# A change to a kernel

A Trainium2 kernel in raw Bass. Each change is traced through the code before it is run; then its result is given, and at the end why.

## The inputs

From the reference program:

~~~python
kernel_name = 'mk_prb_d1_jaxref_r8_77c25b'
~~~

The reference program's inputs, by name, type and shape:

~~~text
L0_attn_source: float32 [32, 256, 128]
L0_attn_Wq: float32 [16, 128, 64]
L0_attn_bq: float32 [16, 64]
L0_attn_Wk: float32 [16, 128, 64]
L0_attn_bk: float32 [16, 64]
L0_attn_Wv: float32 [16, 128, 64]
L0_attn_bv: float32 [16, 64]
L0_attn_Wc: float32 [1024, 128]
L0_attn_bc: float32 [128]
L0_ffn_gate_w: float32 [8, 128]
L0_ffn_gate_b: float32 [8]
L0_ffn_w1: float32 [8, 256, 128]
L0_ffn_b1: float32 [8, 256]
L0_ffn_w3: float32 [8, 256, 128]
L0_ffn_b3: float32 [8, 256]
L0_ffn_w2: float32 [8, 128, 128]
L0_ffn_b2: float32 [8, 128]
L0_ffn_sw1: float32 [256, 128]
L0_ffn_sb1: float32 [256]
L0_ffn_sw3: float32 [256, 128]
L0_ffn_sb3: float32 [256]
L0_ffn_sw2: float32 [128, 128]
L0_ffn_sb2: float32 [128]
~~~

## The kernel

This version passes the check below. Parts that the changes do not touch are left out, as marked.

~~~python
from contextlib import ExitStack
import numpy as np
import concourse.bass as bass
from concourse import mybir
ALU = mybir.AluOpType
ACT = mybir.ActivationFunctionType
AX = mybir.AxisListType
F32 = mybir.dt.float32
F32R = mybir.dt.float32r
I32 = mybir.dt.int32
U32 = mybir.dt.uint32
P = 128
# ... lines 13 to 21 left out
GROUP = 4
# ... lines 23 to 67 left out
def build(nc, source, Wq, bq, Wk, bk, Wv, bv, Wc, bc, gate_w, gate_b, w1, b1, w3, b3, w2, b2,
# ... lines 69 to 72 left out
    TILES = B * KT
    TOKENS = TILES * P
    GROUPS = TILES // GROUP
# ... lines 76 to 86 left out
    STATS_FIRST = 3
    STATS_PARTS = [slice(0, 2 * GROUP * STATS_FIRST), slice(2 * GROUP * STATS_FIRST, TILES)]
    SMALL, CONSTS = 7, 7
    RT_CHOSEN, RT_COUNTED, RT_STEPS = 25, 37, 52
    x_rows = source.rearrange("b l d -> (b l) d")
# ... lines 92 to 98 left out
    with ctx:
# ... lines 100 to 103 left out
        def sem(name):
            return ctx.enter_context(nc.semaphore(name))
# ... lines 106 to 109 left out
        before = sb("before", [P, P], F32R)
# ... lines 111 to 128 left out
        xs = sb("xs", [P, XS, 2 * GROUP, P])
        stats = sb("stats", [P, XS, 2 * GROUP, 6])
        moments = sb("moments", [P, TILES, 2])
        rstd = sb("rstd", [P, TILES])
        xg = sb("xg", [P, 2, GROUP, P])
        xnT = [sb(f"xnT{part}", [P, 2, GROUP * P], F32R) for part in range(2)]
# ... lines 135 to 160 left out
        qk = sb("qk", [P, 2, 2, L])
        masked_s = sb("masked_s", [P, 2, 2, SW])
        probs = sb("probs", [P, 2, 2, SW])
        neg_max = sb("neg_max", [P, 2, 2, KT])
        denom = sb("denom", [P, 2, KT, 2])
        rdenom = sb("rdenom", [P, 2, KT, 2])
        vb = sb("vb", [P, KT, 2 * P])
        vs = sb("vs", [P, 2, KT, P])
        headsT = sb("headsT", [P, 2, L])
        slot = sb("slot", [P, R_PER_SEQ, 2], I32)
        xu = sb("xu", [P, 2, P])
        xuT = [sb(f"xuT{part}", [P, 2, P], F32R) for part in range(2)]
        hb = sb("hb", [P, 4 * P])
        hgl = sb("hgl", [P, 2, 2 * P])
        gmin = sb("gmin", [P, 2, P])
        lclip = sb("lclip", [P, 2, P])
        th = sb("th", [P, 2, P])
        tg = sb("tg", [P, 2, P])
        act_a = sb("act_a", [P, 2, P])
        aT = sb("aT", [P, 2, P])
        yu = sb("yu", [P, 2, P])
        p_qk, p_v, p_s0, p_s1, p_o, p_acc, p_h, p_t = [ps(n) for n in
            ("p_qk", "p_v", "p_s0", "p_s1", "p_o", "p_acc", "p_h", "p_t")]
        p_s = [p_s0, p_s1]
        zeroed = sem("zeroed")
        zeroed_dve = sem("zeroed_dve")
        consts = sem("consts")
        bias_raw_in = sem("bias_raw_in")
        bias_hi = sem("bias_hi")
        bias_lo = sem("bias_lo")
        bias_in = sem("bias_in")
        bias_ordered = sem("bias_ordered")
        bias_in_dram = sem("bias_in_dram")
        b13_in = [sem(f"b13_in_{name}") for name in ("shared", "routed")]
        small_in = sem("small_in")
        raw_qkv_in = sem("raw_qkv_in")
        raw_13_in = [sem(f"raw_13_in{i}") for i in range(2)]
        raw_w2_in = sem("raw_w2_in")
        first_raw_in = sem("first_raw_in")
        wT_done = sem("wT_done")
        w2T_done = sem("w2T_done")
        gate_hi = sem("gate_hi")
        w2T_ready = sem("w2T_ready")
        wT_hi = sem("wT_hi")
        wT_lo = sem("wT_lo")
        qkv_hi = sem("qkv_hi")
        weights_ready = sem("weights_ready")
        sum_init = sem("sum_init")
        slots_init = sem("slots_init")
        xs_in = [sem(f"xs_in{i}") for i in range(XS)]
        stats_done = sem("stats_done")
        moments_done = sem("moments_done")
        std_done = sem("std_done")
        rstd_done = sem("rstd_done")
        xg_in = [sem(f"xg_in{i}") for i in range(2)]
        xn_done = sem("xn_done")
        xn_stored = [sem(f"xn_stored{i}") for i in range(2)]
        xnT_done = sem("xnT_done")
        xnT_hi = sem("xnT_hi")
        xnT_lo = sem("xnT_lo")
        xnT_stored = [sem(f"xnT_stored{i}") for i in range(2)]
        gate_done = sem("gate_done")
        logits_ready = sem("logits_ready")
        rt = sem("rt")
        gate_sub = sem("gate_sub")
        gate_exp = sem("gate_exp")
        counted = sem("counted")
        scattered = [sem(f"scattered{h}") for h in range(HALVES)]
        slots_in = [sem(f"slots_in{h}") for h in range(HALVES)]
        first_xT = sem("first_xT")
        xT_in = [sem(f"xT_in{i}") for i in range(2)]
        qk_proj = sem("qk_proj")
        qk_ready = sem("qk_ready")
        scores_done = sem("scores_done")
        masked = sem("masked")
        probs_ready = sem("probs_ready")
        rdenom_done = sem("rdenom_done")
        v_proj = sem("v_proj")
        v_biased = sem("v_biased")
        v_scaled = sem("v_scaled")
        av_done = sem("av_done")
        heads_ready = sem("heads_ready")
        wc_done = sem("wc_done")
        y_ready = sem("y_ready")
        added = sem("added")
        slot_ready = sem("slot_ready")
        xu_in = [sem(f"xu_in{i}") for i in range(2)]
        xuT_done = sem("xuT_done")
        xuT_hi = sem("xuT_hi")
        xuT_lo = sem("xuT_lo")
        h_done = sem("h_done")
        h_biased = sem("h_biased")
        hgl_done = sem("hgl_done")
        g_ready = sem("g_ready")
        l_ready = sem("l_ready")
        tanh_done = sem("tanh_done")
        tg_done = sem("tg_done")
        a_ready = sem("a_ready")
        aT_done = sem("aT_done")
        aT_ready = sem("aT_ready")
        yu_done = sem("yu_done")
        yu_ready = sem("yu_ready")
        out_stored = sem("out_stored")
        waits_apart = sem("waits_apart")
        def apart(eng):
            eng.sem_inc(waits_apart, 1)
        def unit(b, s):
            return Unit(b, s, B)
        def group_at(b, s, late):
            if not is_int(b):
                return None
            k = STEPS * b + s - late
            g = k // 2 + 1
            return g if k >= 0 and k % 2 == 0 and g < GROUPS else None
        def half_at(b, s, late):
            if not is_int(b):
                return None
            for h in range(HALVES):
                if STEPS * b + s == 2 * (GROUPS // HALVES * (h + 1) - 2) + 3 + late:
                    return h
            return None
        def w13_raw(e):
            return raw[:, 3 if e == E else 2 + e % 2, 0:4 * P].rearrange("p (w u d) -> p w u d", w=2, u=2)
        w2_raw = raw[:, 0, :].rearrange("p (e f) -> p e f", e=E)
        sw2_raw, gate_raw = raw_first[:, 0, :], raw_first[0:E, 1, :]
        def stats_at(b, s):
            k = STEPS * b + s if is_int(b) else 0
            return STATS_FIRST + k // 2 if k % 2 and k // 2 < GROUPS // 2 - STATS_FIRST else None
        w13_steps = (3, 4, 6, 11, 12, 14, 19, 20)
        def w13_at(b, s):
            return w13_steps.index(STEPS * b + s) if is_int(b) and STEPS * b + s in w13_steps else None
# ... lines 292 to 297 stand in the diff
                for par in range(2):
                    sequence(i, par)
            with eng.Fori(FIRST_R // 2 + 1, END_R // 2) as i:
                for par in range(2):
                    sequence(i, par)
            for i in range(END_R // 2, B // 2):
                for par in range(2):
# ... lines 305 to 310 stand in the diff
                sp.dma_start(raw13[w * NE + E:w * NE + NE, :], shared.rearrange("(a f) -> a f", a=1)).then_inc(bias_raw_in, 16)
            sp.dma_start(raw2[0:E, :], b2).then_inc(bias_raw_in, 16)
            sp.dma_start(raw2[E:NE, :], sb2.rearrange("(a f) -> a f", a=1)).then_inc(bias_raw_in, 16)
            for i, w in enumerate((Wq, Wk, Wv)):
                sp.dma_start(raw[:, i, :].rearrange("p (h k) -> p h k", h=H), w.rearrange("h d k -> d h k")).then_inc(raw_qkv_in, 16)
            def load_w13(e):
                for w, (routed, shared) in enumerate(((w1, sw1), (w3, sw3))):
                    src = routed[e] if e < E else shared
                    sp.dma_start(w13_raw(e)[:, w], src.rearrange("(u p) d -> p u d", p=P)).then_inc(raw_13_in[1 if e == E else e % 2], 16)
            load_w13(E)
            sp.dma_start(sw2_raw, sw2).then_inc(first_raw_in, 16)
            sp.dma_start(gate_raw, gate_w).then_inc(first_raw_in, 16)
            sp.dma_start(wc[:, :, :], Wc.rearrange("(c p) n -> p c n", p=P)).then_inc(small_in, 16)
            for j, bias in enumerate((bq, bk)):
                sp.dma_start(bqk[:, j, :], bias.rearrange("(c u) k -> (u k) c", u=2), allow_slow_non_contiguous=True).then_inc(small_in, 16)
            sp.dma_start(gate_bb[:, :], gate_b.rearrange("(a e) -> a e", a=1).to_broadcast([P, E])).then_inc(small_in, 16)
# ... lines 327 to 335 stand in the diff
                sp.dma_start(bias_dram[:, w, :], bias13[w * NE:(w + 1) * NE, :]).then_inc(bias_in_dram, 16)
            def spread_bias(e0, e1):
                src = bias_dram[e0:e1].rearrange("e w f -> (e w f)").rearrange("(a n) -> a n", a=1)
                sp.dma_start(b13[:, e0 * 4 * P:e1 * 4 * P], src.to_broadcast([P, (e1 - e0) * 4 * P])).then_inc(b13_in[e0 == 0], 16)
            sp.wait_ge(zeroed, 1)
            sp.wait_ge(bias_hi, 1)
            sp.wait_ge(bias_lo, 1)
            for part, row in enumerate((0, 32)):
                sp.dma_start(b2r[row:row + 1, :].bitcast(F32).rearrange("p (e d) -> p e d", e=NE), bias2[1 + part][:, :].bitcast(F32)).then_inc(bias_in, 16)
            sp.wait_ge(bias_in_dram, 32)
            spread_bias(E, NE)
            sp.wait_ge(zeroed_dve, 1)
            sp.dma_start(xn_dram[TOKENS:TOKENS + P, :], zeros[:, :]).then_inc(sum_init, 16)
            sp.dma_start(sum_dram[TOKENS:TOKENS + P, :], zeros[:, :]).then_inc(sum_init, 16)
            def store_xn(g):
                sp.wait_ge(xn_done, g + 1)
                sp.dma_start(xn_dram[g * GROUP * P:(g + 1) * GROUP * P].rearrange("(t p) d -> p t d", p=P), xg[:, g % 2]).then_inc(xn_stored[g % 2], 16)
            def store_xnT(g):
                sp.wait_ge(xnT_lo, g + 1)
                for part in range(2):
                    n = GROUP // KT
                    dst = xnT_dram[g * n:(g + 1) * n].rearrange("s p (a l) -> p s a l", a=2)[:, :, part]
                    sp.dma_start(dst, xnT[part][:, g % 2].bitcast(F32).rearrange("p (s l) -> p s l", l=L)).then_inc(xnT_stored[g % 2], 16)
            def load_seq(b, par):
                sp.dma_start(xT[par][:, :, :].bitcast(F32).rearrange("p a l -> p (a l)"),
                             xnT_dram[bass.ds(b, 1)].rearrange("s p n -> (s p) n")).then_inc(xT_in[par], 16)
            def copy_out(lo, hi):
                def rows(t):
                    return t[lo:hi].rearrange("(a r) d -> a (r d)", a=P)
                sp.dma_start(rows(out_rows), rows(sum_dram)).then_inc(out_stored, 16)
            def load_slots(h):
                sp.wait_ge(scattered[h], 16 * 2 * HT)
                sp.dma_start(slots[:, h * RT:(h + 1) * RT, :].rearrange("p j c -> p (j c)"),
                             slots_dram[h].rearrange("(p j) c -> p (j c)", p=P)).then_inc(slots_in[h], 16)
            sp.wait_ge(weights_ready, 2)
            load_w13(0)
            sp.dma_start(w2_raw, w2.rearrange("e d f -> d e f")).then_inc(raw_w2_in, 16)
            sp.wait_ge(wT_done, 1)
            load_w13(1)
            store_xn(0)
            store_xnT(0)
            def init_sum(k):
                lo, hi = k * TOKENS // 4, (k + 1) * TOKENS // 4
                sp.dma_start(sum_dram[lo:hi].rearrange("(a r) d -> a (r d)", a=P), x_rows[lo:hi].rearrange("(a r) d -> a (r d)", a=P)).then_inc(sum_init, 16)
            for b in range(FIRST_R):
                for s in range(STEPS):
                    g = group_at(b, s, 0)
                    if g is not None:
                        if g + 1 < GROUPS:
                            sp.wait_ge(xnT_done, g)
                            sp.wait_ge(xn_stored[(g - 1) % 2], 16 * ((g - 1) // 2 + 1))
                            load_x(g + 1)
                        store_xn(g)
                    g = group_at(b, s, 1)
                    if g is not None:
                        store_xnT(g)
                    if STEPS * b + s in range(6, 10):
                        init_sum(STEPS * b + s - 6)
                    if STEPS * b + s == 16:
                        spread_bias(0, E)
                    e = w13_at(b, s)
                    if e is not None and e + 2 < E:
                        sp.wait_ge(wT_done, e + 2)
                        load_w13(e + 2)
                    h = half_at(b, s, SCATTERS_LATE + SCATTER_STEPS)
                    if h is not None:
                        load_slots(h)
                sp.wait_ge(v_proj, PAIRS // 2 * (b + 1))
                g = (b + 2) // (GROUP // KT)
                sp.wait_ge(xnT_stored[g % 2], 32 * (g // 2 + 1))
                load_seq(b + 2, b % 2)
            def reload(i0, i1):
                with sp.Fori(i0, i1) as i:
                    for par in range(2):
                        sp.wait_ge(v_proj, PAIRS // 2 * (2 * i + par + 1))
                        apart(sp)
                        load_seq(2 * i + par + 2, par)
            last = RT - 1
            done_in = FIRST_R + last // R_PER_SEQ
            need = max(add_index_of_tile(done_in, last % R_PER_SEQ), add_index_of_seq(HALF_SEQS - 1)) + 1
            reload(FIRST_R // 2, FIRST_R // 2 + 1)
            load_slots(HALVES - 1)
            reload(FIRST_R // 2 + 1, done_in // 2 + 1)
            sp.wait_ge(added, 16 * need)
            copy_out(0, TOKENS // HALVES)
            reload(done_in // 2 + 1, B // 2 - 1)
            sp.wait_ge(added, 16 * (add_index_of_seq(END_R - 1) + 1))
            copy_out(TOKENS // HALVES, END_R * L)
            sp.wait_ge(added, 16 * (add_index_of_seq(B - 1) + 1))
            copy_out(END_R * L, TOKENS)
            sp.wait_ge(out_stored, 48)
        @block.gpsimd
        def _(pool):
            pool.memset(b2r[:, :].bitcast(F32), 0.0).then_inc(zeroed, 1)
            pool.memset(ident[:, :], 0.0).then_inc(zeroed, 1)
            pool.memset(mask[:, :], 0.0).then_inc(zeroed, 1)
            pool.memset(before_f[:, :], 1.0).then_inc(zeroed, 1)
            pool.wait_ge(zeroed, 4)
            pool.affine_select(out=ident[:, :], in_=ident[:, :], compare_op=ALU.not_equal, fill=1.0, base=0,
                               pattern=[[-1, P]], channel_multiplier=1).then_inc(consts, 1)
            pool.affine_select(out=mask[:, 0:P], in_=mask[:, 0:P], compare_op=ALU.is_ge, fill=MASKED, base=0,
                               pattern=[[1, P]], channel_multiplier=-1).then_inc(consts, 1)
            pool.affine_select(out=before_f[:, :], in_=before_f[:, :], compare_op=ALU.is_ge, fill=0.0,
                               base=-1, pattern=[[1, P]], channel_multiplier=-1).then_inc(consts, 1)
            pool.iota(token_no[:, :], [[P, TILES]], base=0, channel_multiplier=1).then_inc(consts, 1)
            pool.iota(tile_no[:, :], [[1, RT]], base=0, channel_multiplier=0,
                      allow_small_or_imprecise_dtypes=True).then_inc(consts, 1)
            empty = slots[:, 0:RT, :]
            pool.iota(empty[:, :, 0], [[0, RT]], base=TOKENS, channel_multiplier=1).then_inc(consts, 1)
            pool.memset(empty[:, :, 1], 0).then_inc(consts, 1)
# ... lines 446 to 459 stand in the diff
                    pool.wait_ge(rt, RT_STEPS * (h + 1))
                late = max(part - first, 0)
                n0 = (part - late) * SCATTERS + late * SCATTERS // 2
                n1 = n0 + (SCATTERS // 2 if part >= first else SCATTERS)
                for n in range(n0, min(n1, 2 * HT)):
                    c, t = divmod(n, HT)
                    pool.indirect_dma_start(
                        out=slots_dram[h][:, :], out_offset=bass.IndirectOffsetOnAxis(ap=slot_row[:, h, c, t:t + 1], axis=0),
                        in_=pairs[:, h, c, t, :], in_offset=None).then_inc(scattered[h], 16)
            def gather(u):
                if is_int(u.r) and u.r in (0, RT):
                    pool.wait_ge(slots_in[u.r // RT], 16)
                if not is_int(u.r) and u.j == 0:
                    pool.wait_ge(slots_in[HALVES - 1], 16)
                if not is_int(u.r) or u.r >= R_PER_SEQ:
                    pool.wait_ge(added, 16 * (add_index_of_tile(u.b - 1, u.j) + 1))
                pool.tensor_copy(slot[:, u.j, :], slots[:, bass.ds(u.r, 1), :].rearrange("p a c -> p (a c)")).then_inc(slot_ready, 1)
                if not is_int(u.r) or u.r >= 2:
                    pool.wait_ge(xuT_done, u.r - 1)
                    apart(pool)
                pool.wait_ge(slot_ready, u.r + 1)
                apart(pool)
                pool.indirect_dma_start(out=xu[:, u.j % 2, :], out_offset=None, in_=xn_dram[:, :],
                                        in_offset=bass.IndirectOffsetOnAxis(ap=slot[:, u.j, 0:1].bitcast(U32), axis=0)).then_inc(xu_in[u.j % 2], 16)
            def before_add(n):
                if is_int(n) and n == 0:
                    pool.wait_ge(sum_init, 16 * 6)
                else:
                    pool.wait_ge(added, 16 * n)
                    apart(pool)
            def add_tile(u):
                pool.wait_ge(yu_ready, u.r + 1)
                apart(pool)
                before_add(add_index_of_tile(u.b, u.j))
                pool.indirect_dma_start(out=sum_dram[:, :], out_offset=bass.IndirectOffsetOnAxis(ap=slot[:, u.j, 0:1].bitcast(U32), axis=0),
                                        in_=yu[:, u.q, :], in_offset=None, compute_op=ALU.add).then_inc(added, 16)
            def add_seq(b, par):
                pool.wait_ge(y_ready, b + 1)
                apart(pool)
                before_add(add_index_of_seq(b))
                pool.dma_start(sum_dram[bass.ds(b * L, L)].rearrange("(t p) d -> p t d", p=P), yout[par][:, :, :],
                               accum_op=ALU.add).then_inc(added, 16)
            def sequence(i, par):
                b = 2 * i + par
# ... lines 504 to 510 stand in the diff
                    u = unit(b, s - 3)
                    if u.routed:
                        add_tile(u)
                    if s == 3 and not (is_int(b) and b == 0):
                        add_seq(b - 1, 1 - par)
                    for part in range(2 * SCATTER_STEPS):
# ... lines 517 to 523 stand in the diff
        def _(act):
            def load_stats(g):
                if g >= XS:
                    act.wait_ge(stats_done, g - XS + 1)
                act.dma_start(xs[:, g % XS], x_rows[g * 2 * GROUP * P:(g + 1) * 2 * GROUP * P].rearrange("(t p) d -> p t d", p=P)).then_inc(xs_in[g % XS], 16)
            def split_w13(e, bank):
                act.wait_ge(wT_done, 1 if e == E else e + 2)
                for w in range(2):
                    ins = act.activation(w13[0][:, (4 * e + 2 * w) * P:(4 * e + 2 * w + 2) * P].rearrange("p (two j) -> p two j", two=2),
                                         bank[:, 2 * P * w:2 * P * (w + 1)].rearrange("p (j two) -> p two j", two=2), ACT.Copy)
                ins.then_inc(wT_hi, 1)
            def halve_w2(e, n, bank, k):
                act.wait_ge(w2T_done, k)
                act.activation(w2T[:, e * P:(e + n) * P], bank[:, 0:n * P], ACT.Copy, scale=0.5).then_inc(w2T_ready, 1)
            def take_root(part):
                act.wait_ge(moments_done, part + 1)
                cols = STATS_PARTS[part]
                act.activation(rstd[:, cols], rstd[:, cols], ACT.Sqrt).then_inc(std_done, 1)
            for g in range(XS + STATS_FIRST):
                load_stats(g)
            take_root(0)
            act.wait_ge(raw_qkv_in, 48)
            for i in range(3):
                act.activation(wqkv[0][:, i, :], raw[:, i, :], ACT.Copy).then_inc(qkv_hi, 1)
            split_w13(E, p_s[0])
            halve_w2(E, 1, p_h, 1)
            act.activation(gateT[0][:, :], p_h[:, P:P + E], ACT.Copy).then_inc(gate_hi, 1)
            def split_xnT(g):
                act.wait_ge(xnT_done, g + 1)
                if g >= 2:
                    act.wait_ge(xnT_stored[g % 2], 32 * (g // 2))
                act.activation(xnT[0][:, g % 2, :], p_t[:, :], ACT.Copy).then_inc(xnT_hi, 1)
            def copy_logits(g):
                act.wait_ge(gate_done, g + 1)
                act.activation(logits[:, g * GROUP:(g + 1) * GROUP, :].rearrange("p t e -> p (t e)"), p_t[:, 0:GROUP * E],
                               ACT.Copy).then_inc(logits_ready, 1)
            def qk_evac(b, p):
                act.wait_ge(qk_proj, PAIRS * b + p + 1)
                for j in range(2):
                    ins = act.activation(qk[:, p % 2, j, :], p_qk[:, j * L:(j + 1) * L], ACT.Identity, bias=bqk[:, j, p:p + 1])
                ins.then_inc(qk_ready, 1)
            def exps(b, p, hh):
                if hh == 0 and not (is_int(b) and b == 0 and p < 2):
                    act.wait_ge(av_done, PAIRS * b + p - 1)
                act.wait_ge(masked, 2 * (PAIRS * b + p) + hh + 1)
                for kt in range(KT):
                    cols = slice(QOFF[kt], QOFF[kt] + QCOLS[kt])
                    ins = act.activation(probs[:, p % 2, hh, cols], masked_s[:, p % 2, hh, cols], ACT.Exp,
                                         bias=neg_max[:, p % 2, hh, kt:kt + 1], scale=-1.0,
                                         accum_out=denom[:, p % 2, kt, hh:hh + 1])
                ins.then_inc(probs_ready, 1)
            def heads_evac(b, p):
                act.wait_ge(av_done, PAIRS * b + p + 1)
# ... lines 577 to 614 left out
                    if s + 1 < STEPS and u.routed:
                        split_xu(u)
                    if unit(b, s - 2).routed:
                        weigh(unit(b, s - 2))
                    g = group_at(b, s, 1)
                    if g is not None:
                        split_xnT(g)
                    g = group_at(b, s, 2)
                    if g is not None:
                        copy_logits(g)
                    g = stats_at(b, s)
                    if g is not None and g + XS < GROUPS // 2:
                        load_stats(g + XS)
                    if g == GROUPS // 2 - 1:
                        take_root(1)
                    h = half_at(b, s, 2)
                    if h is not None:
                        act.wait_ge(gate_sub, h + 1)
                        act.activation(score[:, :, :], score[:, :, :], ACT.Exp).then_inc(gate_exp, 1)
            split_xnT(0)
            act.wait_ge(xnT_hi, 1)
            for par in range(2):
                act.activation(xT[par][:, 0, :], xnT[0][:, 0, par * L:(par + 1) * L].bitcast(F32), ACT.Copy).then_inc(first_xT, 1)
            act.wait_ge(small_in, 16 * SMALL)
            qk_evac(0, 0)
            copy_logits(0)
            main_loop(act, sequence)
            heads_evac(B - 1, PAIRS - 1)
        @block.tensor
        def _(pe):
            def three(dst, stat, mov, start, stop, **kw):
                pe.matmul(dst, stat[0], mov[0], start=start, stop=False, **kw)
                pe.matmul(dst, stat[1], mov[0], start=False, stop=False, **kw)
                return pe.matmul(dst, stat[0], mov[1], start=False, stop=stop, **kw)
            def turn_w13(e, bank):
                if e < E:
                    pe.wait_ge(wT_lo, e + 1)
                pe.wait_ge(raw_13_in[1 if e == E else e % 2], 32 if e == E else 32 * (e // 2 + 1 + e % 2))
                for w in range(2):
                    for u in range(2):
                        ins = pe.transpose(bank[:, (2 * w + u) * P:(2 * w + u + 1) * P], w13_raw(e)[:, w, u, :], ident[:, :])
                ins.then_inc(wT_done, 1)
            def turn_w2(k):
                pe.wait_ge(raw_w2_in, 16)
                for e in range(4):
                    ins = pe.transpose(p_h[:, e * P:(e + 1) * P], w2_raw[:, 4 * k + e, :], ident[:, :])
                ins.then_inc(w2T_done, 1)
            pe.wait_ge(consts, 3)
            turn_w13(E, p_s[0])
            pe.wait_ge(first_raw_in, 32)
            pe.transpose(p_h[:, 0:P], sw2_raw, ident[:, :])
            pe.transpose(p_h[:, P:P + E], gate_raw, ident[0:E, 0:E]).then_inc(w2T_done, 1)
            def wait_turned(b, s):
                if STEPS * b + s >= 1:
                    pe.wait_ge(aT_ready, units_before(b) + min(s, 2))
            def turn_xn(g, b, s):
                pe.wait_ge(xn_done, g + 1)
                if g >= 1:
                    pe.wait_ge(logits_ready, g)
                wait_turned(b, s)
                for t in range(GROUP):
                    ins = pe.transpose(p_t[:, t * P:(t + 1) * P], xg[:, g % 2, t, :], ident[:, :])
                ins.then_inc(xnT_done, 1)
            def gate(g, b, s):
                pe.wait_ge(xnT_lo, g + 1)
                wait_turned(b, s)
                for t in range(GROUP):
                    cols = slice(t * P, (t + 1) * P)
                    ins = three(p_t[:, t * E:(t + 1) * E], [xnT[k][:, g % 2, cols] for k in range(2)],
                                [gateT[k][:, :] for k in range(2)], start=True, stop=True, skip_group_check=True)
                ins.then_inc(gate_done, 1)
            def count_tokens(h, b):
                pe.wait_ge(h_biased, units_before(b + 1))
                pe.wait_ge(wT_lo, NE)
                pe.wait_ge(rt, RT_STEPS * h + RT_CHOSEN)
                m = chosen[:, :, :].rearrange("p t e -> p (t e)")
                pe.matmul(p_h[:, 0:HT * E], before[:, :], m, start=True, stop=True, skip_group_check=True)
                pe.matmul(p_h[:, HT * E:2 * HT * E], ones[:, :], m, start=True, stop=True, skip_group_check=True).then_inc(counted, 1)
            def turn_xu(u, b, s):
                pe.wait_ge(xu_in[u.j % 2], 16 * ((u.r - u.j % 2) // 2 + 1) if is_int(u.r) else 8 * (u.r - u.j % 2) + 16)
                pe.wait_ge(heads_ready, PAIRS * b + s)
                pe.transpose(p_o[:, L:L + P], xu[:, u.j % 2, :], ident[:, :]).then_inc(xuT_done, 1)
            def unit_in(u, par):
                if not (is_int(u.n) and u.n == 0):
                    pe.wait_ge(h_biased, u.n)
                if u.tt == 0 and is_int(u.b) and 0 < u.b <= 3:
                    pe.wait_ge(wT_lo, sum(k < STEPS * u.b for k in w13_steps) + 1)
                for h in range(HALVES):
                    if u.tt == 0 and is_int(u.b) and h in [half_at(u.b - 1, s, 6) for s in range(2, STEPS)]:
                        pe.wait_ge(rt, RT_STEPS * h + RT_COUNTED)
                if u.shared:
                    stat = [xT[par][:, k, u.tt * P:(u.tt + 1) * P] for k in range(2)]
                    w = [w[:, E * 4 * P:] for w in w13]
                else:
                    pe.wait_ge(xuT_lo, u.r + 1)
                    stat = [xuT[k][:, u.q, :] for k in range(2)]
                    at = bass.ds(expert[u.j] * (4 * P), 4 * P)
                    w = [w[:, at] for w in w13]
                three(p_h[:, :], stat, w, start=True, stop=True).then_inc(h_done, 1)
            def unit_turn(u, b, s):
                pe.wait_ge(a_ready, u.n + 1)
                g = group_at(b, s, 2)
                if g is not None:
                    pe.wait_ge(xnT_lo, g + 1)
                g = group_at(b, s, 3)
                if g is not None:
                    pe.wait_ge(logits_ready, g + 1)
                if unit(b, s - 3).routed:
                    pe.wait_ge(yu_ready, unit(b, s - 3).r + 1)
                pe.transpose(p_t[:, P:2 * P], act_a[:, u.q, :], ident[:, :]).then_inc(aT_done, 1)
            def unit_out(u, b, s):
                pe.wait_ge(aT_ready, u.n + 1)
# ... lines 727 to 855 left out
            pe.wait_ge(small_in, 16 * SMALL)
            main_loop(pe, sequence)
            out_projection(B - 1, PAIRS - 2)
            values(B - 1, PAIRS - 1, None)
            out_projection(B - 1, PAIRS - 1)
        @block.vector
        def _(dve):
            dve.memset(zeros[:, :], 0.0).then_inc(zeroed_dve, 1)
            dve.memset(ones2[:, :].bitcast(F32), 0.0).then_inc(zeroed_dve, 1)
            dve.wait_ge(zeroed_dve, 2)
            for row in (0, 32):
                dve.memset(ones2[row:row + 1, :].bitcast(F32), 1.0)
            dve.memset(ones[:, :].bitcast(F32), 1.0)
            for e in range(E):
                dve.memset(first_key[:, e:e + 1], float(E - e))
            dve.memset(restart[:, :, 1:], 1.0)
            dve.memset(restart[:, :, 0:1], 0.0).then_inc(weights_ready, 1)
            dve.wait_ge(bias_raw_in, 16 * 6)
            dve.tensor_copy(bias13[:, :].rearrange("p (two j) -> p two j", two=2),
                            bias13_raw[:, :].rearrange("p (j two) -> p two j", two=2)).then_inc(bias_ordered, 1)
            dve.tensor_copy(bias2[1][:, :], bias2[0][:, :]).then_inc(bias_hi, 1)
            dve.wait_ge(bias_hi, 1)
            dve.tensor_tensor(bias2[2][:, :], bias2[0][:, :], bias2[1][:, :].bitcast(F32), ALU.subtract).then_inc(bias_lo, 1)
            dve.wait_ge(consts, 3)
            dve.tensor_copy(before[:, :], before_f[:, :])
            def statistics(g):
                dve.wait_ge(xs_in[g % XS], 16 * (g // XS + 1))
                for t in range(2 * GROUP):
                    ins = dve.bn_stats(stats[:, g % XS, t, :], xs[:, g % XS, t, :])
                ins.then_inc(stats_done, 1)
                dve.wait_ge(stats_done, g + 1)
                for t in range(2 * GROUP):
                    ins = dve.bn_aggr(moments[:, 2 * GROUP * g + t, :], stats[:, g % XS, t, :])
                return ins
            def add_eps(part):
                dve.wait_ge(rstd_done, 2 * part + 1)
                cols = STATS_PARTS[part]
                dve.tensor_scalar(rstd[:, cols], moments[:, cols, 1], EPS, None, ALU.add).then_inc(moments_done, 1)
            def invert_std(part):
                dve.wait_ge(std_done, part + 1)
                cols = STATS_PARTS[part]
                dve.reciprocal(rstd[:, cols], rstd[:, cols]).then_inc(rstd_done, 1)
                dve.wait_ge(rstd_done, 2 * part + 2)
            def split_w13(e, bank):
                dve.wait_ge(wT_hi, 1 if e == E else e + 2)
                for w in range(2):
                    def halves(t):
                        return t[:, (4 * e + 2 * w) * P:(4 * e + 2 * w + 2) * P].rearrange("p (two j) -> p two j", two=2)
                    ins = dve.tensor_tensor(halves(w13[1]), bank[:, 2 * P * w:2 * P * (w + 1)].rearrange("p (j two) -> p two j", two=2),
                                            halves(w13[0]).bitcast(F32), ALU.subtract)
                ins.then_inc(wT_lo, 1)
            for g in range(STATS_FIRST):
                ins = statistics(g)
# ... lines 909 to 914 stand in the diff
            ins.then_inc(weights_ready, 1)
            def split_xnT(g):
                dve.wait_ge(xnT_hi, g + 1)
                if g >= 2:
                    dve.wait_ge(xnT_stored[g % 2], 32 * (g // 2))
                dve.tensor_tensor(xnT[1][:, g % 2, :], p_t[:, :], xnT[0][:, g % 2, :].bitcast(F32), ALU.subtract).then_inc(xnT_lo, 1)
            k = [0]
            def then(ins):
                k[0] += 1
                ins.then_inc(rt, 1)
                dve.wait_ge(rt, k[0])
            def over_experts(t):
                return t[:, :].unsqueeze(2).to_broadcast([P, HT, E])
            def subtract_max(h):
                lg = logits[:, h * HT:(h + 1) * HT, :]
                dve.wait_ge(logits_ready, GROUPS // HALVES * (h + 1))
                then(dve.tensor_reduce(red[0][:, :], lg, AX.X, ALU.max))
                dve.tensor_tensor(score[:, :, :], lg, over_experts(red[0]), ALU.subtract).then_inc(gate_sub, 1)
            def gate_softmax(h):
                dve.wait_ge(consts, CONSTS)
                dve.wait_ge(gate_exp, h + 1)
                then(dve.tensor_reduce(red[0][:, :], score[:, :, :], AX.X, ALU.add))
                then(dve.reciprocal(red[1][:, :], red[0][:, :]))
                then(dve.tensor_tensor(score[:, :, :], score[:, :, :], over_experts(red[1]), ALU.mult))
                then(dve.tensor_tensor(ranked[:, :, :], score[:, :, :], gate_bb[:, :].unsqueeze(1).to_broadcast([P, HT, E]), ALU.add))
            def choose(h, c):
                keys = first_key[:, :].unsqueeze(1).to_broadcast([P, HT, E])
                then(dve.tensor_reduce(red[0][:, :], ranked[:, :, :], AX.X, ALU.max))
                then(dve.tensor_tensor(scratch[:, :, :], ranked[:, :, :], over_experts(red[0]), ALU.is_equal))
                then(dve.tensor_tensor(scratch[:, :, :], scratch[:, :, :], keys, ALU.mult))
                then(dve.tensor_reduce(red[0][:, :], scratch[:, :, :], AX.X, ALU.max))
                then(dve.tensor_tensor(hit[c][:, :, :], keys, over_experts(red[0]), ALU.is_equal))
                if c == 0:
                    then(dve.scalar_tensor_tensor(out=ranked[:, :, :], in0=hit[0][:, :, :], scalar=MASKED, in1=ranked[:, :, :],
                                                  op0=ALU.mult, op1=ALU.add))
                then(dve.tensor_tensor(scratch[:, :, :], hit[c][:, :, :], score[:, :, :], ALU.mult))
                then(dve.tensor_reduce(weight[c][:, :], scratch[:, :, :], AX.X, ALU.add))
                then(dve.tensor_copy(pairs[:, h, c, :, 1].bitcast(F32), weight[c][:, :]))
                then(dve.tensor_copy(pairs[:, h, c, :, 0], token_no[:, h * HT:(h + 1) * HT]))
            def choose_first(h):
                choose(h, 0)
            def choose_second(h):
                choose(h, 1)
                then(dve.tensor_tensor(chosen[:, :, :], hit[0][:, :, :], hit[1][:, :, :], ALU.add))
                assert k[0] == RT_STEPS * h + RT_CHOSEN, k[0]
            def place(h):
                dve.wait_ge(counted, h + 1)
                then(dve.tensor_copy(count[:, :, :], p_h[:, HT * E:2 * HT * E].rearrange("p (t e) -> p e t", e=E)))
                then(dve.tensor_tensor_scan(upto[:, :, :].rearrange("p e t -> p (e t)"), restart[:, :, :].rearrange("p e t -> p (e t)"),
                                            count[:, :, :].rearrange("p e t -> p (e t)"), 0.0, ALU.mult, ALU.add))
                then(dve.tensor_scalar(per_e_i[:, :], upto[:, :, HT - 1], float(P - 1), None, ALU.add))
                then(dve.tensor_single_scalar(per_e_i[:, :], per_e_i[:, :], 7, ALU.arith_shift_right))
                then(dve.tensor_copy(per_e[0][:, :], per_e_i[:, :]))
                then(dve.memset(per_e[1][:, :], 1.0))
                then(dve.tensor_tensor_scan(per_e[2][:, :], per_e[1][:, :], per_e[0][:, :], 0.0, ALU.mult, ALU.add))
                then(dve.tensor_tensor(per_e[3][:, :], per_e[2][:, :], per_e[0][:, :], ALU.subtract))
                then(dve.tensor_scalar(per_e[3][:, :], per_e[3][:, :], float(P), None, ALU.mult))
                then(dve.tensor_tensor(upto[:, :, :], upto[:, :, :], count[:, :, :], ALU.subtract))
# ... lines 973 to 976 left out
            def place_choice(h, c):
                then(dve.tensor_tensor(scratch[:, :, :], hit[c][:, :, :], ranked[:, :, :], ALU.mult))
# ... lines 979 to 982 left out
                then(dve.scalar_tensor_tensor(out=slot_row[:, h, c, :], in0=slot_i[1][:, :], scalar=float(RT), in1=slot_i[2][:, :],
                                              op0=ALU.mult, op1=ALU.add))
# ... lines 985 to 1016 left out
            def scale_values(b, p):
# ... lines 1018 to 1021 left out
                dve.tensor_tensor(vs[:, p % 2].rearrange("p t (h k) -> p t h k", h=2),
                                  vb[:, :, :].rearrange("p t (h k) -> p t h k", h=4)[:, :, 2 * (p % 2):2 * (p % 2) + 2, :],
                                  rdenom[:, p % 2].unsqueeze(3).to_broadcast([P, KT, 2, DK]), ALU.mult).then_inc(v_scaled, 1)
            def split_xu(u):
                dve.wait_ge(xuT_hi, u.r + 1)
                dve.tensor_tensor(xuT[1][:, u.q, :], p_o[:, L:L + P], xuT[0][:, u.q, :].bitcast(F32), ALU.subtract).then_inc(xuT_lo, 1)
            def unit_product(u, expert):
# ... lines 1029 to 1034 left out
                dve.tensor_tensor(hgl[:, u.q, :], hb[:, 2 * P:4 * P], hb[:, 0:2 * P], ALU.mult).then_inc(hgl_done, 1)
# ... lines 1036 to 1039 left out
            def unit_gate(u):
                dve.wait_ge(tanh_done, u.n + 1)
                dve.scalar_tensor_tensor(out=tg[:, u.q, :], in0=th[:, u.q, :], scalar=1.0, in1=gmin[:, u.q, :],
                                         op0=ALU.add, op1=ALU.mult).then_inc(tg_done, 1)
            def unit_linear(u):
# ... lines 1045 to 1047 left out
                dve.scalar_tensor_tensor(out=act_a[:, u.q, :], in0=lclip[:, u.q, :], scalar=1.0, in1=tg[:, u.q, :],
                                         op0=ALU.add, op1=ALU.mult).then_inc(a_ready, 1)
# ... lines 1050 to 1055 left out
            def sequence(i, par):
                b = 2 * i + par
                for s in range(STEPS):
# ... lines 1059 to 1064 left out
                    if g is not None:
                        ins = statistics(g)
                        if g == GROUPS // 2 - 1:
                            ins.then_inc(rstd_done, 1)
# ... lines 1069 to 1106 left out
            dve.tensor_tensor(gateT[1][:, :], p_h[:, P:P + E], gateT[0][:, :].bitcast(F32), ALU.subtract).then_inc(weights_ready, 1)
# ... lines 1108 to 1125 left out
~~~

## The check

Each version is built for the chip and then run in the instruction-level simulator with its race detector on. The run must end, and the outputs must be finite and agree with the reference within bounds. A version can fail by a data race, a semaphore race, a deadlock, NaN or inf, wrong values, a read of memory that it has not written, or a refusal by the build. The simulator fills memory that was never written with NaN and refuses most reads of bytes that still belong to an earlier tile.

## Change 1, to the kernel above

~~~diff
--- before.py
+++ after.py
@@ -292,6 +292,14 @@
         def w2_at(b, s):
             return b if is_int(b) and b < E // 4 and s == 2 else None
         weight_of_slot = slot[:, :, 1:2].bitcast(F32)
+        def normalise(eng, g):
+            eng.wait_ge(rstd_done, 2 if g < 2 * STATS_FIRST else 4)
+            eng.wait_ge(xg_in[g % 2], 16 * (g // 2 + 1))
+            for t in range(GROUP):
+                n = g * GROUP + t
+                ins = eng.tensor_scalar(xg[:, g % 2, t, :], xg[:, g % 2, t, :], moments[:, n, 0:1], rstd[:, n:n + 1],
+                                        ALU.subtract, ALU.mult)
+            ins.then_inc(xn_done, 1)
         block = ctx.enter_context(nc.Block())
         def main_loop(eng, sequence):
             for i in range(FIRST_R // 2 + 1):
@@ -305,6 +313,9 @@
                     sequence(i, par)
         @block.sync
         def _(sp):
+            def load_x(g):
+                sp.dma_start(xg[:, g % 2], x_rows[g * GROUP * P:(g + 1) * GROUP * P].rearrange("(t p) d -> p t d", p=P)).then_inc(xg_in[g % 2], 16)
+            load_x(0)
             raw13, raw2 = bias13_raw, bias2[0]
             for w, (routed, shared) in enumerate(((b1, sb1), (b3, sb3))):
                 sp.dma_start(raw13[w * NE:w * NE + E, :], routed).then_inc(bias_raw_in, 16)
@@ -327,9 +338,6 @@
             for k, bias in enumerate((bc, sb2)):
                 sp.dma_start(out_bias[:, k, :], bias.rearrange("(a e) -> a e", a=1).to_broadcast([P, P])).then_inc(small_in, 16)
             sp.dma_start(bv_bb[:, :], bv.rearrange("h k -> (h k)").rearrange("(a n) -> a n", a=1).to_broadcast([P, H * DK])).then_inc(small_in, 16)
-            def load_x(g):
-                sp.dma_start(xg[:, g % 2], x_rows[g * GROUP * P:(g + 1) * GROUP * P].rearrange("(t p) d -> p t d", p=P)).then_inc(xg_in[g % 2], 16)
-            load_x(0)
             load_x(1)
             sp.wait_ge(bias_ordered, 1)
             for w in range(2):
@@ -446,14 +454,6 @@
             pool.wait_ge(consts, CONSTS)
             for h in range(HALVES):
                 pool.dma_start(slots_dram[h].rearrange("(p j) c -> p (j c)", p=P), empty.rearrange("p j c -> p (j c)")).then_inc(slots_init, 16)
-            def normalise(g):
-                pool.wait_ge(rstd_done, 2 if g < 2 * STATS_FIRST else 4)
-                pool.wait_ge(xg_in[g % 2], 16 * (g // 2 + 1))
-                for t in range(GROUP):
-                    n = g * GROUP + t
-                    ins = pool.tensor_scalar(xg[:, g % 2, t, :], xg[:, g % 2, t, :], moments[:, n, 0:1], rstd[:, n:n + 1],
-                                             ALU.subtract, ALU.mult)
-                ins.then_inc(xn_done, 1)
             def scatter_slots(h, part, first):
                 if part == 0:
                     pool.wait_ge(slots_init, 16 * HALVES)
@@ -504,7 +504,7 @@
                 for s in range(STEPS):
                     g = group_at(b, s, 0)
                     if g is not None:
-                        normalise(g)
+                        normalise(pool, g)
                     nxt = unit(b, s + 2)
                     if s + 2 < STEPS and nxt.routed:
                         gather(nxt)
@@ -517,7 +517,6 @@
                         h = half_at(b, s, SCATTERS_LATE + part)
                         if h is not None:
                             scatter_slots(h, part, STEPS * (FIRST_R - b) - s + part)
-            normalise(0)
             main_loop(pool, sequence)
             add_seq(B - 1, 1)
         @block.scalar
@@ -909,6 +908,7 @@
             ins.then_inc(rstd_done, 1)
             add_eps(0)
             invert_std(0)
+            normalise(dve, 0)
             for i in range(3):
                 dve.wait_ge(qkv_hi, i + 1)
                 ins = dve.tensor_tensor(wqkv[1][:, i, :], raw[:, i, :], wqkv[0][:, i, :].bitcast(F32), ALU.subtract)
~~~

### Trace

**Step 1. Hunks in order.**
- Hunk 1 adds a shared `normalise(eng, g)` ahead of the block. It touches `rstd_done`, `xg_in[g % 2]`, `xg[:, g % 2]`, `moments`, `rstd` and `xn_done`.
- Hunk 2 moves `load_x` and `load_x(0)` to the head of the sync queue. It touches `xg[:, 0]` and `xg_in[0]`.
- Hunk 3 removes them from the old place. `load_x(1)` stays ahead of `sp.wait_ge(bias_ordered, 1)`.
- Hunk 4 removes the Pool-local `normalise`.
- Hunk 5 makes the Pool sequence call `normalise(pool, g)`.
- Hunk 6 removes `normalise(0)` from before Pool's `main_loop`.
- Hunk 7 adds `normalise(dve, 0)` after `invert_std(0)` on Vector.

**Step 2. Hunks 2 and 3, the early load.** `load_x(0)` writes `xg[:, 0]` from rows 0 to 511 and adds 16 to `xg_in[0]`. Could an earlier user of `xg[:, 0]` be overwritten? It is the first instruction on the sync queue, and the first printed readers of slot 0 are `normalise(·, 0)`, then the store and the transposes. `xg` has its own `sb` tensor. The next load into slot 0 is `load_x(2)`, issued at k=2 - 2 = 0 for g=1, behind `sp.wait_ge(xnT_done, 1)` and `sp.wait_ge(xn_stored[0], 16)`. So the wait `xg_in[0] >= 16` has only the first load as its source, and both of those waits separate it from the second. The semaphores of the bias loads are separate from `xg_in`, so moving the call does not alter their counts. `load_x(1)` uses `xg_in[1]` and needs no event from Vector or Pool.

**Step 3. Hunk 1, operands and names.** `ALU`, `GROUP`, `STATS_FIRST`, `moments`, `rstd`, `xg` and the semaphores exist before the `def`. Calls happen later, inside engine bodies. On Vector, `tensor_scalar` receives an SBUF fp32 input [128, 128], two [128, 1] fp32 scalars from SBUF, and an SBUF fp32 output. The Trainium skill's page on VectorE requires two [P, 1] scalars to share a dtype. `sb("moments", ...)` and `sb("rstd", ...)` both take the default, and every tensor starts at the same partition. Input and output are the same access pattern, so an element is replaced at its own place; there is no shifted overlap.

**Step 4. Hunk 7, does Vector see finished statistics?** A read after a write on Vector needs a semaphore. `statistics(0..2)` writes `moments` columns 0 to 23. The last `bn_aggr` carries `ins.then_inc(rstd_done, 1)`, giving 1. `add_eps(0)` waits for `2 * 0 + 1` = 1 and writes `rstd[:, 0:24]`, adding to `moments_done`. ScalarE takes the root and raises `std_done`. `invert_std(0)` waits for that, writes the reciprocal, raises `rstd_done` to 2 and waits for 2. `normalise(dve, 0)` waits for 2 again and then reads columns 0 to 3 of both. Each producer is waited for. The four instructions t = 0..3 touch disjoint slices of `xg[:, 0]`, so they need nothing between them.

**Step 5. Hunk 7, can Vector hang there?** It waits for `xg_in[0] >= 16`, fed by the first sync DMA, which has no wait in front. The root on ScalarE sits behind `load_stats(g)` for g up to XS + 2; those wait on `stats_done` up to 3, which `statistics(2)` supplies before this point. The later `qkv_hi` waits merely start a little later. No cycle arises. The outer `ins` is not disturbed, because `normalise` has its own local one and the `for i in range(3)` loop assigns it again.

**Step 6. Hunks 4, 5 and 6, what Pool does first now.** After `pool.wait_ge(consts, CONSTS)` and the `slots_dram` DMAs, Pool goes straight into `main_loop`. At b=0, s=0: `group_at(0, 0, 0)` has k=0, so g = 1. Pool runs `normalise(pool, 1)`. Its waits are `rstd_done >= 2` (1 < 6) and `xg_in[1] >= 16`. The tiles are 4 to 7, the slot is 1. At k=2 the call is g=2, at k=4 g=3, up to GROUPS-1. The last ones wait for `rstd_done >= 4`. Each adds one to `xn_done`, as before; the total over both engines is unchanged.

**Step 7. Who supplies `xn_done = 1`?** In the old kernel Pool alone incremented it, group 0 before group 1. Now Vector increments it after its fourth `tensor_scalar` of group 0, and Pool after its fourth of group 1. Is Pool's increment placed after Vector's by anything?
- `rstd_done >= 2` is reached when Vector's reciprocal completes, before Vector's `normalise(dve, 0)` has run.
- `xg_in[1] >= 16` comes from `load_x(1)`. The sync queue reaches that call without waiting on `xn_done` or on any event following Vector's normalisation.
- `consts` and `slots_init` are Pool and DMA events with no Vector part here.

So both groups become ready from the same event, `rstd_done = 2`, and proceed on two engines. The skill's architecture page says the engines run in parallel and meet only through semaphores. No edge leads from Vector's increment to Pool's, nor the other way.

**Step 8. Who relies on the value 1?** `store_xn(0)` issues `sp.wait_ge(xn_done, g + 1)`, that is 1, and then reads `xg[:, 0]` to DRAM. `turn_xn(g, b, s)` contains `pe.wait_ge(xn_done, g + 1)` before transposing `xg[:, g % 2]`; its g=0 call stands in left-out lines, but `split_xnT(0)` waits for `xnT_done >= 1`, so that turn must exist. Either increment can satisfy PE's wait. If Pool's comes first, the store and the transposes read slot 0 while Vector is still replacing raw `x` with normalised `x`. That would also be a data conflict on `xg[:, 0]`. For g=1 the threshold is 2, which requires both increments, so that wait is sound.

**Step 9. Could timing hide this?** Vector is the faster engine for this operation and its data arrives earlier, so Vector's increment probably lands first in one simulated schedule, and the values may come out right. Pool may be delayed further if the shared SBUF port pair is held by Vector. Neither is an ordering. A port lock is not a semaphore, and the race detector judges order by waits. The ambiguity exists on every schedule, as the two increments are unordered on all of them.

**Step 10. Remaining places.** Slot 0 reuse by `load_x(2)` follows `xnT_done >= 1` and the group 0 store; the first inherits the ambiguous wait. Pool's `normalise(pool, 2)` needs `xg_in[0] >= 32`, hence the second load. These are consequences, with no separate fault.

**Step 11. Weighing.** Operands, statistics order, load order and progress hold. The single fault is `xn_done` being incremented by two unordered engines while two consumers wait for 1. The semaphore ambiguity is certain on every schedule; the wrong read of `xg[:, 0]` only follows if Pool wins. The forecast is that the check reports a semaphore race on `xn_done` first, with the data race on `xg` as the second candidate.

Verdict before the run: it fails with a semaphore race (chance of passing: 5 in 100).

### Result

The version failed with a semaphore race.

~~~text
SemaphoreRace: Pool (I-373) increments semaphore 136:xn_done from 1 to 2 and is not ordered after PE (I-3501)'s wait for it >= 1, which can be met by DVE (I-8018) (incremented it to 1) and also by this update: on hardware the wait may pass after either.
~~~

## Trying a fix

Steps 7 and 8 found it: DVE (I-8018) is `normalise(dve, 0)`, Pool (I-373) likely `normalise(pool, 1)`, and PE (I-3501) the group 0 turn. Pool's increment needs an order after Vector's; one wait before Pool's loop serves both PE's wait and `store_xn(0)`.

~~~diff
--- before.py
+++ after.py
@@ -518,4 +518,5 @@
                         if h is not None:
                             scatter_slots(h, part, STEPS * (FIRST_R - b) - s + part)
+            pool.wait_ge(xn_done, 1)
             main_loop(pool, sequence)
             add_seq(B - 1, 1)
~~~

Only Vector can now bring `xn_done` to 1, and every Pool increment follows it, so the waits for 1 guard slot 0 and `load_x(2)` inherits that order. Vector's path needs from Pool only `consts` and earlier events, so no cycle arises. The later counts stay the same. The remaining risk is a second fault in left-out lines, which seems small because Pool formerly stood behind `rstd_done` at this very place. Chance of passing: 92 in 100.

The patched version passed the check.

The run reported no race, though the patched version was not run on a chip. The patch cures the fault: Vector alone can bring `xn_done` to 1. It gives up the overlap of Pool's group 1 with Vector's group 0, which use different slots. Naming PE's wait as the group 0 turn rests on left-out lines.

## Why change 1 failed

An increment that a wait for at least a count did not count, and that could meet that wait in place of a counted one, must be ordered after that wait or after the increments that it counted. Pool's increment was ordered after neither PE's wait for 1 nor Vector's increment. Before the change one Pool queue ran `normalise(0)` ahead of `main_loop`, so the value 1 meant group 0.

A chip could be harmed: the architecture page orders engines only through semaphores, so if Pool finished first, PE could transpose `xg[:, 0]` before Vector had normalised it, unless a wait in the left-out lines already holds PE back. That outcome is not run.

The trace in hindsight. Step 7 decided it.

Step 8 is false in "the store and the transposes read slot 0 while Vector is still replacing": `store_xn(0)` stands behind `sp.wait_ge(weights_ready, 2)`. The second increment of `weights_ready` follows `normalise(dve, 0)` on Vector's in-order queue. So the store cannot read slot 0 too early, although Pool's increment is unordered against its wait as well. Its wait for 1 is then already met by Vector's increment, so no ambiguity lies there. Only PE's read may come too early.

PE's g=0 call stands in left-out lines; step 8 inferred it from `split_xnT(0)`. Step 3's common start partition rested on the left-out `sb`. The failing run shows that Pool's increment was not ordered after PE's wait.

To carry over. When one call of a counted producer moves to another engine, check for each threshold on the shared semaphore whether the other engine's increment could meet it first, and whether that increment is ordered after the wait or after the increments that the wait counts. An earlier wait in the consumer's queue may protect the data, as `sp.wait_ge(weights_ready, 2)` does for the store: the threshold is then already met.
